# Filler matmuls on the TensorE queue during the attention prologue (warm-up, first projections and first score pass)

A Trainium2 kernel in raw Bass, reviewed for correctness before it was run.

## The reference

~~~python
import numpy as np
import jax
import jax.numpy as jnp
def _softmax(x, axis=-1):
    return jax.nn.softmax(x, axis=axis)
def _gelu(x):
    return jax.nn.gelu(x, approximate=True)
def _silu(x):
    return jax.nn.silu(x)
def _sigmoid(x):
    return jax.nn.sigmoid(x)
def _layernorm(x, axis=-1, eps=1e-05):
    m = jnp.mean(x, axis=axis, keepdims=True)
    v = jnp.var(x, axis=axis, keepdims=True)
    return (x - m) / jnp.sqrt(v + eps)
def _scatter_add(tgt, idx, src, axis=0):
    return tgt.at[idx].add(src)
def _segment_sum(src, seg, n):
    return jax.ops.segment_sum(src, seg, n)
kernel_name = 'mk_flamingo_gated_d1_seqx_r4_9ecc74'
def setup_inputs(seed: int=0):
    np.random.seed(seed)
    _w = jnp.asarray
    def _rec_inputs():
        import jax
        import jax.numpy as jnp
        _rk = jax.random.key(seed)
        x = -0.0002928 + 1 * jax.random.normal(jax.random.fold_in(_rk, 1), (16, 128, 512), jnp.float32)
        _lenS = 128 - jax.random.randint(jax.random.fold_in(_rk, 7), (16,), 0, max(1, 128 // 4) + 1, jnp.int32)
        _lenS2 = 128 - jax.random.randint(jax.random.fold_in(_rk, 8), (16,), 0, max(1, 128 // 4) + 1, jnp.int32)
        _ctx_2048P = jax.random.normal(jax.random.fold_in(_rk, 11), (16, 16, 512), jnp.float32)
        _ctx_2048c = jax.random.dirichlet(jax.random.fold_in(_rk, 511), 0.3 * jnp.ones((16,), jnp.float32), (16, 128))
        _ctx_2048t = jnp.einsum('bsk,bkd->bsd', _ctx_2048c, _ctx_2048P)
        _ctx_2048t = _ctx_2048t * jax.lax.rsqrt(jnp.mean(jnp.square(_ctx_2048t)) + 1e-12) * 0.953939
        ctx_2048 = -1.39393e-06 + 0.999914 * (_ctx_2048t + 0.3 * jax.random.normal(jax.random.fold_in(_rk, 611), (16, 128, 512), jnp.float32))
        _g = jax.random.normal(jax.random.fold_in(_rk, 9001), (2, 1), jnp.float32)
        _g = jnp.sign(_g) * jnp.maximum(jnp.abs(_g), 1.0) + (_g == 0) * 1.0
        g_xattn = _g[0]
        g_ffn = _g[1]
        return (x, ctx_2048, g_xattn, g_ffn)
    x, ctx_2048, g_xattn, g_ffn = _rec_inputs()
    def _L0_xattn_setup():
        import jax, jax.numpy as jnp
        import numpy as np
        N_HEADS = 8
        ROPE_BASE = 10000.0
        def _rope(x, d):
            t = x.shape[2]
            theta = 1.0 / ROPE_BASE ** (jnp.arange(0, d, 2, dtype=jnp.float32) / d)
            idx = jnp.arange(t, dtype=jnp.float32)[:, None] * theta[None, :]
            idx2 = jnp.concatenate([idx, idx], axis=-1)
            cos = jnp.cos(idx2)[None, None, :, :]
            sin = jnp.sin(idx2)[None, None, :, :]
            x_rope, x_pass = (x[..., :d], x[..., d:])
            d2 = d // 2
            neg_half = jnp.concatenate([-x_rope[..., d2:], x_rope[..., :d2]], axis=-1)
            x_rope = x_rope * cos + neg_half * sin
            return jnp.concatenate([x_rope, x_pass], axis=-1)
        def _proj(W, b, x):
            return jnp.einsum('oc,bct->bot', W, x) + b[None, :, None]
        key = jax.random.key(seed)
        ks = jax.random.split(key, 12)
        B, CH, T = (4, 128, 512)
        s = 1.0 / np.sqrt(CH)
        return {'x': jax.random.normal(ks[0], (B, CH, T), jnp.float32), 'c': jax.random.normal(ks[1], (B, CH, T), jnp.float32), 'Wq': jax.random.normal(ks[2], (CH, CH), jnp.float32) * s, 'bq': jax.random.normal(ks[3], (CH,), jnp.float32) * 0.01, 'Wk': jax.random.normal(ks[4], (CH, CH), jnp.float32) * s, 'bk': jax.random.normal(ks[5], (CH,), jnp.float32) * 0.01, 'Wv': jax.random.normal(ks[6], (CH, CH), jnp.float32) * s, 'bv': jax.random.normal(ks[7], (CH,), jnp.float32) * 0.01, 'Wo': jax.random.normal(ks[8], (CH, CH), jnp.float32) * s, 'bo': jax.random.normal(ks[9], (CH,), jnp.float32) * 0.01}
    _L0_xattn_all = _L0_xattn_setup()
    _L0_xattn_in = {k: v for k, v in _L0_xattn_all.items() if k in ('Wq', 'bq', 'Wk', 'bk', 'Wv', 'bv', 'Wo', 'bo')}
    del _L0_xattn_all
    def _L0_ffn_setup():
        import jax, jax.numpy as jnp
        import numpy as np
        _FP4_LUT = jnp.array([0.0, 0.5, 1.0, 1.5, 2.0, 3.0, 4.0, 6.0, -0.0, -0.5, -1.0, -1.5, -2.0, -3.0, -4.0, -6.0], dtype=jnp.float32)
        GROUP_SIZE = 128
        EPS = 1e-06
        def _dequant_fp4(packed_i32, scales_f16, group_size):
            out_f, in_p = packed_i32.shape
            w = packed_i32.astype(jnp.uint32)
            shifts = jnp.arange(8, dtype=jnp.uint32) * 4
            nib = w[:, :, None] >> shifts & jnp.uint32(15)
            vals = _FP4_LUT[nib.astype(jnp.int32)].reshape(out_f, in_p * 8)
            s = scales_f16.astype(jnp.float32).T
            s_full = jnp.repeat(s, group_size, axis=1)
            return vals * s_full
        key = jax.random.key(seed)
        k1, k2, k3, k4, k5 = jax.random.split(key, 5)
        B, S, H, I = (4, 512, 512, 1408)
        x = jax.random.normal(k1, (B, S, H), dtype=jnp.float32)
        gate_up_packed = jax.random.randint(k2, (2 * I, H // 8), 0, 2147483647, dtype=jnp.int32)
        gate_up_scales = jax.random.uniform(k3, (H // GROUP_SIZE, 2 * I), dtype=jnp.float32).astype(jnp.float16)
        down_packed = jax.random.randint(k4, (H, I // 8), 0, 2147483647, dtype=jnp.int32)
        down_scales = jax.random.uniform(k5, (I // GROUP_SIZE, H), dtype=jnp.float32).astype(jnp.float16)
        return {'x': x, 'gate_up_packed': gate_up_packed, 'gate_up_scales': gate_up_scales, 'down_packed': down_packed, 'down_scales': down_scales}
    _L0_ffn_all = _L0_ffn_setup()
    _L0_ffn_in = {k: v for k, v in _L0_ffn_all.items() if k in ('gate_up_packed', 'gate_up_scales', 'down_packed', 'down_scales')}
    del _L0_ffn_all
    return {'x': x, 'ctx_2048': ctx_2048, 'g_xattn': g_xattn, 'g_ffn': g_ffn, 'L0_xattn_Wq': _L0_xattn_in['Wq'], 'L0_xattn_bq': _L0_xattn_in['bq'], 'L0_xattn_Wk': _L0_xattn_in['Wk'], 'L0_xattn_bk': _L0_xattn_in['bk'], 'L0_xattn_Wv': _L0_xattn_in['Wv'], 'L0_xattn_bv': _L0_xattn_in['bv'], 'L0_xattn_Wo': _L0_xattn_in['Wo'], 'L0_xattn_bo': _L0_xattn_in['bo'], 'L0_ffn_gate_up_packed': _L0_ffn_in['gate_up_packed'], 'L0_ffn_gate_up_scales': _L0_ffn_in['gate_up_scales'], 'L0_ffn_down_packed': _L0_ffn_in['down_packed'], 'L0_ffn_down_scales': _L0_ffn_in['down_scales']}
def reference(x, ctx_2048, g_xattn, g_ffn, L0_xattn_Wq, L0_xattn_bq, L0_xattn_Wk, L0_xattn_bk, L0_xattn_Wv, L0_xattn_bv, L0_xattn_Wo, L0_xattn_bo, L0_ffn_gate_up_packed, L0_ffn_gate_up_scales, L0_ffn_down_packed, L0_ffn_down_scales):
    import jax
    import jax.numpy as jnp
    def _L0_xattn_ref(x, c, Wq, bq, Wk, bk, Wv, bv, Wo, bo):
        import jax, jax.numpy as jnp
        import numpy as np
        N_HEADS = 8
        ROPE_BASE = 10000.0
        def _rope(x, d):
            t = x.shape[2]
            theta = 1.0 / ROPE_BASE ** (jnp.arange(0, d, 2, dtype=jnp.float32) / d)
            idx = jnp.arange(t, dtype=jnp.float32)[:, None] * theta[None, :]
            idx2 = jnp.concatenate([idx, idx], axis=-1)
            cos = jnp.cos(idx2)[None, None, :, :]
            sin = jnp.sin(idx2)[None, None, :, :]
            x_rope, x_pass = (x[..., :d], x[..., d:])
            d2 = d // 2
            neg_half = jnp.concatenate([-x_rope[..., d2:], x_rope[..., :d2]], axis=-1)
            x_rope = x_rope * cos + neg_half * sin
            return jnp.concatenate([x_rope, x_pass], axis=-1)
        def _proj(W, b, x):
            return jnp.einsum('oc,bct->bot', W, x) + b[None, :, None]
        b, ch, t_t = x.shape
        t_s = c.shape[2]
        h = N_HEADS
        kc = ch // h
        d_rope = int(kc * 0.5)
        q = _proj(Wq, bq, x)
        k = _proj(Wk, bk, c)
        v = _proj(Wv, bv, c)
        q = q.reshape(b, h, kc, t_t).transpose(0, 1, 3, 2)
        k = k.reshape(b, h, kc, t_s).transpose(0, 1, 3, 2)
        v = v.reshape(b, h, kc, t_s).transpose(0, 1, 3, 2)
        q = _rope(q, d_rope)
        k = _rope(k, d_rope)
        scores = jnp.einsum('bhqd,bhkd->bhqk', q, k) / jnp.sqrt(jnp.float32(kc))
        p_attn = jax.nn.softmax(scores, axis=-1)
        out = jnp.einsum('bhqk,bhkd->bhqd', p_attn, v)
        out = out.transpose(0, 1, 3, 2).reshape(b, ch, t_t)
        return _proj(Wo, bo, out)
    def _L0_ffn_ref(x, gate_up_packed, gate_up_scales, down_packed, down_scales):
        import jax, jax.numpy as jnp
        import numpy as np
        _FP4_LUT = jnp.array([0.0, 0.5, 1.0, 1.5, 2.0, 3.0, 4.0, 6.0, -0.0, -0.5, -1.0, -1.5, -2.0, -3.0, -4.0, -6.0], dtype=jnp.float32)
        GROUP_SIZE = 128
        EPS = 1e-06
        def _dequant_fp4(packed_i32, scales_f16, group_size):
            out_f, in_p = packed_i32.shape
            w = packed_i32.astype(jnp.uint32)
            shifts = jnp.arange(8, dtype=jnp.uint32) * 4
            nib = w[:, :, None] >> shifts & jnp.uint32(15)
            vals = _FP4_LUT[nib.astype(jnp.int32)].reshape(out_f, in_p * 8)
            s = scales_f16.astype(jnp.float32).T
            s_full = jnp.repeat(s, group_size, axis=1)
            return vals * s_full
        I = gate_up_packed.shape[0] // 2
        w_gu = _dequant_fp4(gate_up_packed, gate_up_scales, GROUP_SIZE)
        w_down = _dequant_fp4(down_packed, down_scales, GROUP_SIZE)
        gate_up = jnp.einsum('bsh,oh->bso', x, w_gu)
        gate, up = (gate_up[..., :I], gate_up[..., I:])
        h = jax.nn.silu(gate) * up
        y = jnp.einsum('bsi,hi->bsh', h, w_down)
        rms = jnp.sqrt(jnp.mean(y * y, axis=-1, keepdims=True) + EPS)
        return y / rms
    x = x + jnp.tanh(g_xattn[0]) * _L0_xattn_ref(_layernorm(x, axis=-1), ctx_2048, L0_xattn_Wq, L0_xattn_bq, L0_xattn_Wk, L0_xattn_bk, L0_xattn_Wv, L0_xattn_bv, L0_xattn_Wo, L0_xattn_bo)
    x = x + jnp.tanh(g_ffn[0]) * _L0_ffn_ref(_layernorm(x, axis=-1), L0_ffn_gate_up_packed, L0_ffn_gate_up_scales, L0_ffn_down_packed, L0_ffn_down_scales)
    return x
_drawn_inputs = setup_inputs
def setup_inputs(seed=0):
    import zlib
    import numpy as np
    out = dict(_drawn_inputs(seed))
    spreads = {}
    factors = {'L0_xattn_bq': 24.867, 'L0_xattn_bk': 52.095, 'L0_xattn_bv': 8.0, 'L0_xattn_bo': 8.0}
    for name, (base, spread) in spreads.items():
        noise = np.random.default_rng([zlib.crc32(name.encode()), seed]).standard_normal(out[name].shape)
        drawn = base * np.exp(spread * noise) if base else spread * noise
        out[name] = jnp.asarray(drawn.astype(out[name].dtype))
    for name, factor in factors.items():
        out[name] = (out[name] * factor).astype(out[name].dtype)
    return out
~~~

## The kernel before

This version passed the check below.

Parts that the change does not touch are left out, as marked.

~~~python
from contextlib import ExitStack
import numpy as np
import concourse.bass as bass
from concourse import mybir
ALU = mybir.AluOpType
ACT = mybir.ActivationFunctionType
AXIS_X = mybir.AxisListType.X
F32 = mybir.dt.float32
F32R = mybir.dt.float32r
BF16 = mybir.dt.bfloat16
F16 = mybir.dt.float16
FP8E3 = mybir.dt.float8e3
U32 = mybir.dt.uint32
P = 128
B = 16
T = 512
HEADS = 8
KC = P // HEADS
ROT = KC // 2
KT = T // P
INNER = 1408
IT = INNER // P
GU = 2 * INNER // P
LN_EPS = 1e-5
RMS_EPS = 1e-6
SCORE_SCALE = KC ** -0.5
STACK = 64
MAX_ROWS = 2
DATA_ROWS = 3 * KC
QUAD = 4
QUADS = HEADS // QUAD
PAIRS = HEADS // 2
GROUP = 4
GU_COLS = 2 * INNER
GU_WORDS, DN_WORDS = KT * GU_COLS // 4, IT * T // 4
BIT_STEPS = 3
SCALE_AT, DN_AT, GU_AT = 2, 3, 10
X_GAIN = 2.0 ** 11
SLOTS = 2 * QUADS * KT
SPANS = QUADS * KT
ST_BANKS, S_BANKS = 3, 2
X_TILES, C_TILES, PROBS = 8, 4, 3
MIX_AT, ROT_AT, PASS_AT, V_AT, INVERT_AT = 5, 2, 3, 11, 9
AHEAD_PROJ = 3
IMG_ROWS, K_ROW0 = 102, 49
GROUPS = B // GROUP
FIRST_TURN, TAIL_AT, WARM = 12, 3, 9
BANKS = 4
NT = (B // GROUP) * IT
LAG = 2
H_RING = 3
STATS_AT, EVAC_AT, SQUARE_AT, ROOT_AT, NORM_AT, OUT_AT, TURN_AT = 1, 2, 3, 5, 5, 6, IT - KT
STEP_ROWS = 6
def score_of(slot):
    return slot // KT, slot % KT
def weight_of(slot):
    span, jj = divmod(slot, 2)
    quad, kt = divmod(span, KT)
    return span, quad, kt, jj
def transposed_items():
    items = []
    for n in range(AHEAD_PROJ):
        items += [("rot", n), ("pass", n)]
    items.append(("v", 0))
    for b in range(B):
        for slot in range(SLOTS):
            if slot == V_AT and b + 1 < B:
                items.append(("v", b + 1))
            items += [("weight", b, 2 * slot), ("weight", b, 2 * slot + 1)]
            if slot == ROT_AT and b + AHEAD_PROJ < B:
                items.append(("rot", b + AHEAD_PROJ))
            if slot == PASS_AT and b + AHEAD_PROJ < B:
                items.append(("pass", b + AHEAD_PROJ))
            if slot == MIX_AT and b >= 2:
                items.append(("mix", b - 2))
    items += [("mix", B - 2), ("mix", B - 1)]
    return items
def score_items():
    return [("score", b, slot) for b in range(B) for slot in range(SLOTS)]
ST_NO = {item: n for n, item in enumerate(transposed_items())}
S_NO = {item: n for n, item in enumerate(score_items())}
def feed_forward(nc, ctx, d, keep, tiles):
    sb = lambda name, shape, dt: ctx.enter_context(nc.sbuf_tensor(name, shape, dt))
    sem = lambda name: ctx.enter_context(nc.semaphore(name))
    two = range(2)
    groups = GROUPS
    xg, xn = tiles["xg"], tiles["xn"]
    stats = sb("stats_ffn", [P, GROUP, 6], F32)
    moments = sb("moments_ffn", [P, GROUP, 2], F32)
    rstd = sb("rstd_ffn", [P, 2, GROUP], F32)
    neg_mean = sb("neg_mean_ffn", [P, GROUP], F32)
    x_head, x_rest = tiles["x_head"], tiles["x_rest"]
    parts, pair, gate = tiles["parts"], tiles["pair"], tiles["gate"]
    up, silu, hidden = tiles["up"], tiles["silu"], tiles["hidden"]
    h_head, h_rest = tiles["h_head"], tiles["h_rest"]
    y_sb, y_out = tiles["y_sb"], tiles["y_out"]
    gu_ps, y_ps = tiles["gu_ps"], tiles["y_ps"]
    rms = sb("rms", [P, 4, GROUP], F32)
    xg_in = [sem(f"xg_in{p}") for p in two]
    stat = sem("stat3")
    dev = sem("dev3")
    negated = sem("negated3")
    inv = sem("inv3")
    normed = sem("normed3")
    turned = sem("turned3")
    x_heads = sem("x_heads")
    x_rests = sem("x_rests")
    gate_done = sem("gate_done")
    up_done = sem("up_done")
    gate_read = sem("gate_read")
    up_read = sem("up_read")
    pairs_ok = sem("pairs_ok")
    gate_ok = sem("gate_ok")
    silu_ok = sem("silu_ok")
    hid_ok = sem("hid_ok")
    h_heads = sem("h_heads")
    h_rests = sem("h_rests")
    down = sem("down")
    y_done = sem("y_done")
    y_even = sem("y_even")
    y_odd = sem("y_odd")
    squared = sem("squared")
    meaned = sem("meaned")
    rooted = sem("rooted")
    gains = sem("gains")
    y_ok = sem("y_ok")
    stored = [sem(f"stored3{p}") for p in two]
    gu_sc = keep["gu_sc"]
    gu_vals = keep["gu_bits"][:].bitcast(FP8E3).rearrange("p (k o) -> p k o", k=KT)
    turn_bank = lambda g, k: 0 if g else k
    def store(sp, g):
        for j in range(GROUP):
            sp.wait_ge(y_ok, g * GROUP + j + 1)
            sp.dma_start(d["out"][g * GROUP + j], y_out[g % 2][:, j]).then_inc(stored[g % 2], 16)
    def take_up(dve, T_, k):
        g, t = divmod(T_, IT)
        at = 4 * T_ + k
        dve.wait_ge(up_done, at + 1)
        bank, out, scale = gu_ps[(2 * k + 1) % BANKS], up[T_ % 2], gu_sc[:, k, IT + t:IT + t + 1]
        if k == 0:
            nc.vector.tensor_scalar(out, bank, scale, None, ALU.mult).then_inc(up_read, 1)
        else:
            dve.wait_ge(up_read, at)
            nc.vector.scalar_tensor_tensor(out, bank, scale, out, ALU.mult, ALU.add).then_inc(up_read, 1)
    def join(dve, T_):
        dve.wait_ge(up_read, 4 * T_ + 4)
        dve.wait_ge(silu_ok, T_ + 1)
        nc.vector.tensor_tensor(hidden[T_ % 2], up[T_ % 2], silu[T_ % 2], ALU.mult).then_inc(hid_ok, 1)
    def hidden_rest(dve, T_):
        dve.wait_ge(h_heads, T_ + 1)
        if T_ >= H_RING:
            dve.wait_ge(down, T_ - H_RING + 1)
        nc.vector.tensor_tensor(h_rest[T_ % H_RING], hidden[T_ % 2], h_head[T_ % H_RING].bitcast(F32),
                                ALU.subtract).then_inc(h_rests, 1)
    def statistics(dve, g, j):
        if j == 0 and g < 2:
            dve.wait_ge(xg_in[g], 16)
        elif j == 0:
            dve.wait_ge(keep["x_ok"], (g + 1) * GROUP)
        nc.vector.bn_stats(stats[:, j, :], xg[g][:, j, :]).then_inc(stat, 1)
        dve.wait_ge(stat, 2 * (g * GROUP + j) + 1)
        if g:
            dve.wait_ge(normed, g * GROUP)
        nc.vector.bn_aggr(moments[:, j, :], stats[:, j, :]).then_inc(stat, 1)
    def invert_dev(pool, g):
        pool.wait_ge(stat, (g + 1) * 2 * GROUP)
        nc.gpsimd.tensor_scalar(neg_mean[:], moments[:, :, 0], -1.0, None, ALU.mult).then_inc(negated, 1)
        nc.gpsimd.tensor_scalar(rstd[:, 0, :], moments[:, :, 1], X_GAIN ** -2, LN_EPS * X_GAIN ** -2, ALU.mult, ALU.add).then_inc(dev, 1)
        pool.wait_ge(dev, g + 1)
        nc.gpsimd.tensor_tensor(rstd[:, 1, :], rstd[:, 0, :], keep["power"][:], ALU.pow).then_inc(inv, 1)
    def root(pool, g):
        pool.wait_ge(squared, (g + 1) * GROUP)
        if g:
            pool.wait_ge(gains, g)
        nc.gpsimd.tensor_scalar(rms[:, 1, :], rms[:, 0, :], 1.0 / T, RMS_EPS, ALU.mult, ALU.add).then_inc(meaned, 1)
        pool.wait_ge(meaned, g + 1)
        nc.gpsimd.tensor_tensor(rms[:, 2, :], rms[:, 1, :], keep["power"][:], ALU.pow).then_inc(rooted, 1)
    def last_root(pool, part):
        cols = slice(2 * part, 2 * part + 2)
        pool.wait_ge(squared, (groups - 1) * GROUP + 2 * part + 2)
        pool.wait_ge(gains, groups - 1)
        nc.gpsimd.tensor_scalar(rms[:, 1, cols], rms[:, 0, cols], 1.0 / T, RMS_EPS, ALU.mult, ALU.add).then_inc(meaned, 1)
        pool.wait_ge(meaned, groups + part)
        nc.gpsimd.tensor_tensor(rms[:, 2, cols], rms[:, 1, cols], keep["power"][:, cols], ALU.pow).then_inc(rooted, 1)
    def normalise(engine, ops, g, j):
        engine.wait_ge(negated, g + 1)
        engine.wait_ge(inv, g + 1)
        if g:
            engine.wait_ge(turned, g * KT)
        ops.tensor_scalar(xn[:, j, :], xg[g][:, j, :], neg_mean[:, j:j + 1], rstd[:, 1, j:j + 1],
                          ALU.add, ALU.mult).then_inc(normed, 1)
    def input_rest(dve, g, k):
        dve.wait_ge(x_heads, g * KT + k + 1)
# ... lines 194 to 197 left out
    def wait_y(engine, g, j):
        if j < GROUP - 1:
            engine.wait_ge(y_done, g * (GROUP - 1) + j + 1)
        else:
            engine.wait_ge(down, (g + 1) * IT)
    def copy_y(dve, g, j):
# ... lines 204 to 329 left out
    def turn_inputs(pe, g, k):
# ... lines 331 to 334 left out
        for j in range(GROUP):
            last = nc.tensor.transpose(gu_ps[turn_bank(g, k)][:, j * P:(j + 1) * P], xn[:, j, k * P:(k + 1) * P], keep["ident"][:])
        last.then_inc(turned, 1)
    def gate_up(pe, T_, n):
# ... lines 339 to 344 left out
        elif at >= 2:
            pe.wait_ge(up_read if is_up else gate_read, at - 1)
        if T_ == 0 and n < KT:
            pe.wait_ge(x_rests, n + 1)
        elif t == 0 and n == 0:
            pe.wait_ge(x_rests, (g + 1) * KT)
        for moving, first in ((x_head, True), (x_rest, False)):
            last = nc.tensor.matmul(gu_ps[n % BANKS], gu_vals[:, k, col:col + P], moving[g % 2][:, k],
                                    start=first, stop=not first)
        last.then_inc(up_done if is_up else gate_done, 1)
    def project_down(pe, T_):
        g, t = divmod(T_, IT)
        pe.wait_ge(h_heads, T_ + 1)
        pe.wait_ge(h_rests, T_ + 1)
        for j in range(GROUP):
            if t == 0 and g:
                if j % 2:
                    pe.wait_ge(y_odd, 2 * (g - 1) + j // 2 + 1)
                else:
                    pe.wait_ge(y_even, 2 * (g - 1) + j // 2 + 1)
            cols = slice(j * P, (j + 1) * P)
            for n, (h, w) in enumerate(((h_head, "dn_head"), (h_head, "dn_rest"), (h_rest, "dn_head"))):
                last = nc.tensor.matmul(y_ps[j], h[T_ % H_RING][:, cols], keep[w][:, t, :],
                                        start=(t == 0 and n == 0), stop=(t == IT - 1 and n == 2))
            if t == IT - 1 and j < GROUP - 1:
# ... lines 370 to 376 left out
def attend(nc, d, keep):
    with ExitStack() as ctx:
        sb = lambda name, shape, dt: ctx.enter_context(nc.sbuf_tensor(name, shape, dt))
        ps = lambda name, shape, dt: ctx.enter_context(nc.psum_tensor(name, shape, dt))
        sem = lambda name: ctx.enter_context(nc.semaphore(name))
# ... lines 382 to 402 left out
        v_all = sb("v_all", [P, 2, KT, QUAD, QUADS, 2 * KC], F32)
        v_ones = [v_all[:, p] for p in two]
        probs = [sb(f"probs{n}", [P, QUAD, T], F32) for n in range(PROBS)]
        max_rows = [sb(f"max_rows{h}", [P, 1 + MAX_ROWS, 2 * 2 * KT], F32R) for h in two]
# ... lines 407 to 419 left out
        s_ps = [ps(f"s_ps{r}", [P, 2, T], F32) for r in range(S_BANKS)]
        pv_ps = ps("pv_ps", [P, T], F32)
        gates_in = sem("gates_in")
        weights_in = sem("weights_in")
# ... lines 424 to 434 left out
        ones_set = sem("ones_set")
        values_set = sem("values_set")
        gated = sem("gated")
        scales_ok = sem("scales_ok")
# ... lines 439 to 478 left out
        WEIGHTS, TABLES = 16 * 3, 16 * 2
        PARTS = 16 * 4
        HALF = 16 * 2
# ... lines 482 to 485 left out
        with ExitStack() as attention:
            over = lambda name, shape, dt: attention.enter_context(nc.sbuf_tensor(name, shape, dt))
# ... lines 488 to 494 left out
        ffn = feed_forward(nc, ctx, d, keep, {
# ... lines 496 to 503 left out
            "gu_ps": [s_ps[0][:, 0], s_ps[0][:, 1], s_ps[1][:, 0], s_ps[1][:, 1]],
            "y_ps": [st_ps[0][:], pv_ps[:], st_ps[1][:], st_ps[2][:]],
        })
        with nc.Block() as block:
# ... lines 508 to 558 left out
            def gather_sums(sp, b, h):
                sp.wait_ge(pv_out[h], b + 1)
                if b >= 2:
                    sp.wait_ge(inverse_out, 16 * QUADS * (b - 1))
                first = KC if h == 0 else 0
                sp.dma_start(sums[b % 2][64 * h:64 * h + 64, :], pv_sb[h][b % 2][first:P:2 * KC, :]).then_inc(sums_in[h], 16)
            def merge_quads(sp, b):
# ... lines 566 to 663 left out
                store_max(sp, 0, 0)
                load_half(sp, 1, 0)
                load_max(sp, 0, 0)
                for w in two:
                    store_projection(sp, 2, w)
                load_x(sp, 4)
                for b in range(B):
                    sync_step(sp, b)
                gather_sums(sp, B - 1, 1)
                merge_quads(sp, B - 1)
                sp.wait_ge(pv_done, B * SPANS)
                load_group(sp, 1)
                store_inverse(sp, B - 1)
                load_inverse(sp, B - 1)
                for g in range(GROUPS):
                    ffn["store"](sp, g)
                for stored_p in ffn["stored"]:
                    sp.wait_ge(stored_p, 16 * B // 2)
            def st_bank(pe, item):
                n = ST_NO[item]
                if n >= ST_BANKS:
                    pe.wait_ge(st_read, n - ST_BANKS + 1)
                return st_ps[n % ST_BANKS]
            def s_bank(pe, item):
                n = S_NO[item]
                if n >= S_BANKS:
                    pe.wait_ge(s_read, n - S_BANKS + 1)
                return s_ps[n % S_BANKS]
            def project_rot(pe, n):
                out = st_bank(pe, ("rot", n))
                pe.wait_ge(normed, n + 1)
                pe.wait_ge(c_in[n % C_TILES], 16 * (n // C_TILES + 1))
                for rows, w, x in ((halves[0], wq, xn), (halves[1], wk, ct[n % C_TILES])):
                    last = nc.tensor.matmul(out[rows], w[:, halves[0]], x[:], start=True, stop=True)
                last.then_inc(st_full, 1)
            def project_pass(pe, n):
                out = st_bank(pe, ("pass", n))
                for rows, w, x in ((halves[0], wq, xn), (halves[1], wk, ct[n % C_TILES])):
                    last = nc.tensor.matmul(out[rows], w[:, halves[1]], x[:], start=True, stop=True)
                last.then_inc(st_full, 1)
            def project_v(pe, n):
                out = st_bank(pe, ("v", n))
                for k in range(KT):
                    last = nc.tensor.matmul(out[:, k * P:(k + 1) * P], ct[n % C_TILES][:, k * P:(k + 1) * P], wv[:],
                                            start=True, stop=True)
                last.then_inc(st_full, 1)
            def score(pe, n, slot):
                j, qt = score_of(slot)
                p = n % 2
                if n == 0:
                    if qt == 0:
                        pe.wait_ge(first_in[j], HALF)
                elif slot % (SLOTS // QUADS) == 0:
                    pe.wait_ge(half_in[p][j // 2], HALF * ((n + 1) // 2))
                out = s_bank(pe, ("score", n, slot))
                for odd in two:
                    rows = slice(STACK * odd, STACK * odd + DATA_ROWS)
                    last = nc.tensor.matmul(out[:, odd, :], q_stack[p][rows, j, qt * P:(qt + 1) * P], k_stack[p][rows, j, :],
                                            start=True, stop=True)
                last.then_inc(s_full, 1)
            def weigh(pe, b, slot):
                span, quad, kt, jj = weight_of(slot)
                p, j = b % 2, 2 * quad + jj
                if slot % (SLOTS // QUADS) == 0:
                    pe.wait_ge(max_in[p][quad], 16 * 2 * turn(b))
                for odd in two:
                    rows = slice(STACK * odd, STACK * odd + DATA_ROWS + MAX_ROWS)
                    out = st_bank(pe, ("weight", b, 2 * slot + odd))
                    nc.tensor.matmul(out[:], k_stack[p][rows, j, kt * P:(kt + 1) * P], q_stack[p][rows, j, :],
                                     start=True, stop=True).then_inc(st_full, 1)
            def values(pe, b, span, part):
                quad, kt = divmod(span, KT)
                at = b * SPANS + span
                cols = halves_t[part]
                pe.wait_ge(st_read, ST_NO["weight", b, 4 * span + 3] + 1)
                if kt == 0 and part == 0:
                    if quad == 0:
                        pe.wait_ge(st_read, ST_NO["v", b] + 1)
                        if b == 0:
                            pe.wait_ge(consts, 6)
                        if b:
                            pe.wait_ge(pv_out[1], b)
                    else:
                        pe.wait_ge(pv_out[0], b + 1)
                for j in range(QUAD):
                    last = nc.tensor.matmul(pv_ps[2 * KC * j:2 * KC * (j + 1), cols], v_ones[b % 2][:, kt, j, quad, :],
                                            probs[at % PROBS][:, j, cols], start=(kt == 0 and part == 0), stop=(kt == KT - 1 and part == 1))
                if part == 1:
                    last.then_inc(pv_done, 1)
            def mix(pe, b):
                if b < B - 1:
                    out = st_bank(pe, ("mix", b))[:]
                else:
                    pe.wait_ge(ffn["gate_read"], 4 * TAIL_AT + 3)
                    out = ffn["gu_ps"][0]
                pe.wait_ge(heads_ok, b + 1)
                nc.tensor.matmul(out, wo[:], heads_out[:], start=True, stop=True).then_inc(st_full, 1)
            def tensor_step(pe, b):
                for slot in range(SLOTS):
                    if b + 1 < B:
                        score(pe, b + 1, slot)
                        if slot == V_AT:
                            project_v(pe, b + 1)
                    weigh(pe, b, slot)
                    if slot == ROT_AT and b + AHEAD_PROJ < B:
                        project_rot(pe, b + AHEAD_PROJ)
                    if slot == PASS_AT and b + AHEAD_PROJ < B:
                        project_pass(pe, b + AHEAD_PROJ)
                    if slot == MIX_AT and b >= 2:
                        mix(pe, b - 2)
                    if slot >= 3:
                        values(pe, b, (slot - 3) // 2, (slot - 3) % 2)
                    elif slot == 0 and b:
                        values(pe, b - 1, SPANS - 2, 1)
                    elif b:
                        values(pe, b - 1, SPANS - 1, slot - 1)
                    if b == B - 1 and FIRST_TURN <= slot < FIRST_TURN + KT:
                        if slot == FIRST_TURN:
                            pe.wait_ge(s_read, B * SLOTS)
                        ffn["turn_inputs"](pe, 0, slot - FIRST_TURN)
            def tensor_feed(pe, T_):
                g, t = divmod(T_, IT)
                if T_ < NT:
                    for n in range(2 if T_ == 0 else 0, 2 * KT):
                        if T_ == 0 and n == KT:
                            pe.wait_ge(gu_turned, 2 * BIT_STEPS)
                        if T_ == TAIL_AT + 1 and n == 0:
                            pe.wait_ge(st_read, ST_NO["mix", B - 1] + 1)
                        ffn["gate_up"](pe, T_, n)
                if T_ == 0:
                    mix(pe, B - 2)
                if T_ == TAIL_AT:
                    mix(pe, B - 1)
                if g + 1 < GROUPS and t >= TURN_AT:
                    ffn["turn_inputs"](pe, g + 1, t - TURN_AT)
                if T_ == LAG:
                    pe.wait_ge(dn_rested, IT)
                    pe.wait_ge(st_read, ST_NO["mix", B - 2] + 1)
                    pe.wait_ge(pv_out[1], B)
                if T_ >= LAG:
                    ffn["project_down"](pe, T_ - LAG)
            @block.tensor
            def _(pe):
                pe.wait_ge(values_set, 1)
                ones = v_ones[0].rearrange("p k j q c -> p (k j q c)")
                for _ in range(WARM):
                    nc.tensor.matmul(pv_ps[:, 0:P], ones[:, 0:P], ones[:, 0:P], start=True, stop=True)
                pe.wait_ge(weights_in, WEIGHTS)
                project_rot(pe, 0)
                project_pass(pe, 0)
                for n in (1, 2):
                    project_rot(pe, n)
                    project_pass(pe, n)
                for slot in range(SLOTS):
                    score(pe, 0, slot)
                    if slot == 3:
                        pe.wait_ge(wv_in, 16)
                        project_v(pe, 0)
                    if slot == 5:
                        pe.wait_ge(wo_in, 16 * 4)
                        nc.tensor.matmul(pv_ps[:, 0:1], wo[:], bias_v[:], start=True, stop=True).then_inc(spread, 1)
                    if slot == 6:
                        pe.wait_ge(gates_in, 32)
                        pe.wait_ge(consts, 5)
                        nc.tensor.matmul(pv_ps[:, 2:4], ones_row[:], gate_in[:], start=True, stop=True).then_inc(spread, 1)
                for b in range(B):
                    tensor_step(pe, b)
                pe.wait_ge(gu_turned, BIT_STEPS)
                for n in two:
                    ffn["gate_up"](pe, 0, n)
                values(pe, B - 1, SPANS - 2, 1)
                for part in two:
                    values(pe, B - 1, SPANS - 1, part)
                for T_ in range(NT + LAG):
                    tensor_feed(pe, T_)
            def bias_half(act, n, w):
                item = ST_NO[("rot", "pass")[w], n]
                act.wait_ge(st_full, item + 1)
                if n >= 2:
                    act.wait_ge(rests[w], n - 1)
                nc.scalar.activation(proj[n % 2][:, w], st_ps[item % ST_BANKS][:], ACT.Identity, bias=bias[:, w:w + 1],
                                     scale=scale[:]).then_inc(st_read, 1)
            def exponential(act, b, tile):
                item = ST_NO["weight", b, tile]
                span, odd = tile // 4, tile % 2
                at = b * SPANS + span
                act.wait_ge(st_full, item + 1)
                if tile % 4 == 0 and at >= PROBS:
                    act.wait_ge(pv_done, at - PROBS + 1)
                nc.scalar.activation(probs[at % PROBS][:, tile % 4, :], st_ps[item % ST_BANKS][:], ACT.Exp).then_inc(st_read, 1)
            def values_out(act, b, h):
                act.wait_ge(pv_done, b * SPANS + (h + 1) * KT)
                if b >= 2:
                    act.wait_ge(heads_ok, b - 1)
                nc.scalar.activation(pv_sb[h][b % 2], pv_ps[:], ACT.Copy).then_inc(pv_out[h], 1)
            def take_v(act, n):
                item = ST_NO["v", n]
                act.wait_ge(st_full, item + 1)
                if n == 0:
                    act.wait_ge(values_set, 2)
                if n >= 2:
                    act.wait_ge(pv_done, (n - 1) * SPANS)
                out = v_ones[n % 2].rearrange("p k j q (a c) -> p (k j) (q a) c", a=2)[:, :, 0:4:3, :]
                nc.scalar.activation(out, st_ps[item % ST_BANKS][:].rearrange("p (x q c) -> p x q c", q=QUADS, c=KC), ACT.Copy).then_inc(st_read, 1)
            def gate(act, b):
                item = ST_NO["mix", b]
                act.wait_ge(st_full, item + 1)
                if b:
                    act.wait_ge(x_ok, b)
                else:
                    act.wait_ge(consts, 6)
                bank = st_ps[item % ST_BANKS][:] if b < B - 1 else ffn["gu_ps"][0]
                nc.scalar.activation(attn[:], bank, ACT.Identity, bias=gate_bias[:],
                                     scale=keep["gates"][:, 0:1]).then_inc(st_read, 1)
            def scalar_step(act, b):
                for slot in range(SLOTS):
                    if slot == 3 and b:
                        values_out(act, b - 1, 1)
                    if slot == 11:
                        values_out(act, b, 0)
                    if slot == V_AT and b + 1 < B:
                        take_v(act, b + 1)
                    for odd in two:
                        exponential(act, b, 2 * slot + odd)
                    if slot == ROT_AT and b + AHEAD_PROJ < B:
                        bias_half(act, b + AHEAD_PROJ, 0)
                    if slot == PASS_AT and b + AHEAD_PROJ < B:
                        bias_half(act, b + AHEAD_PROJ, 1)
                    if slot == MIX_AT and b >= 2:
                        gate(act, b - 2)
            @block.scalar
            def _(act):
                nc.scalar.preload_act_table_set("exp_and_others")
                act.dma_start(wv[:], d["wvT"]).then_inc(wv_in, 16)
                for n, name in enumerate(("g_xattn", "g_ffn")):
                    act.dma_start(gate_in[:, n:n + 1], d[name].rearrange("(a n) -> a n", a=1)).then_inc(gates_in, 16)
                act.wait_ge(consts, 4)
                for n in range(AHEAD_PROJ):
                    if n == 1:
                        store_head(act, 0, 1)
                    bias_half(act, n, 0)
                    bias_half(act, n, 1)
                    if n == 0:
                        for out, name in ((wo, "woT"), (keep["ident"], "ident")):
                            act.dma_start(out[:], d[name]).then_inc(wo_in, 16)
                        for out, name in ((bias_v, "bv"), (bias_o, "bo")):
                            act.dma_start(out[:], d[name].rearrange("(p a) -> p a", a=1)).then_inc(wo_in, 16)
                        act.dma_start(gu_sc16[:], d["gate_up_scales"]).then_inc(scales_in, 16)
                take_v(act, 0)
                act.wait_ge(spread, 2)
                nc.scalar.activation(keep["gates"][:], pv_ps[:, 2:4], ACT.Tanh).then_inc(gated, 1)
                for b in range(B):
                    scalar_step(act, b)
                nc.scalar.preload_act_table_set("silu_and_others")
                values_out(act, B - 1, 1)
                act.wait_ge(scales_ok, 2)
                for T_ in range(NT + 1):
                    ffn["scalar_step"](act, T_)
                    if T_ == 0:
                        gate(act, B - 2)
                    if T_ == TAIL_AT:
                        gate(act, B - 1)
                    if T_ == IT - KT - 1:
                        act.wait_ge(heads_ok, B)
                ffn["last_squares"](act)
            def rotate(engine, ops, n):
                engine.wait_ge(st_read, ST_NO["pass", n] + 1)
                if n:
                    engine.wait_ge(rotated[1], n)
                tile = proj[n % 2]
                ops.tensor_tensor(cross[:], tile[:], sin[:], ALU.mult).then_inc(crossed, 1)
                engine.wait_ge(crossed, n + 1)
                ops.tensor_tensor(tile[:], tile[:], cos[:].unsqueeze(1).to_broadcast([P, 2, T]), ALU.mult).then_inc(cosine, 1)
                engine.wait_ge(cosine, n + 1)
            def split(engine, ops, n, w):
                tile = proj[n % 2][:, w]
                ops.tensor_tensor(tile, tile, cross[:, 1 - w], ALU.add).then_inc(rotated[w], 1)
                engine.wait_ge(rotated[w], n + 1)
                if n:
                    engine.wait_ge(stored[w], PARTS * n)
                ops.tensor_copy(split_head[:, w], tile).then_inc(heads[w], 1)
                engine.wait_ge(heads[w], n + 1)
                ops.tensor_tensor(split_rest[:, w], tile, split_head[:, w].bitcast(F32), ALU.subtract).then_inc(rests[w], 1)
            def inverse_dev(pool, n):
                pool.wait_ge(stat, n * 2 + 2)
                if n:
                    pool.wait_ge(normed, n)
                nc.gpsimd.tensor_scalar(variance[:], moments[:, 1:2], LN_EPS, None, ALU.add).then_inc(guarded, 1)
                pool.wait_ge(guarded, n + 1)
                if n == 0:
                    pool.wait_ge(power_set, 1)
                nc.gpsimd.tensor_tensor(rstd[:], variance[:], power[:, 0:1], ALU.pow).then_inc(dev, 1)
            def normalise(engine, ops, n):
                engine.wait_ge(dev, n + 1)
                engine.wait_ge(negated, n + 1)
                if n:
                    engine.wait_ge(st_full, ST_NO["pass", n - 1] + 1)
                ops.tensor_scalar(xn[:], xt[n % X_TILES], neg_mean[:], rstd[:], ALU.add, ALU.mult).then_inc(normed, 1)
            def scale_heads(engine, ops, b):
                engine.wait_ge(inverse_in, 16 * (b + 1))
                if b:
# ... lines 965 to 1000 left out
            def turn_max(dve, n, h):
                dve.wait_ge(s_read, S_NO["score", n, (h + 1) * SLOTS // QUADS - 1] + 1)
                plain = max_rows[h][:].bitcast(F32)
                nc.vector.tensor_reduce(max_rows[h][:, 1], plain[:, 0].rearrange("p (i a) -> p i a", a=1), AXIS_X, ALU.max,
                                        negate=True).then_inc(max_head[h], 1)
                dve.wait_ge(max_head[h], n + 1)
                with nc.allow_low_precision(reason="two addends, rounded once to the row that the product reads"):
                    nc.vector.tensor_reduce(max_rows[h][:, 2], plain[:, 0:2].rearrange("p r i -> p i r"), AXIS_X, ALU.add,
                                            negate=True).then_inc(max_rest[h], 1)
                dve.wait_ge(max_rest[h], n + 1)
                if n:
# ... lines 1012 to 1017 left out
            def turn_nibbles(dve, words, step, at, done, turned):
# ... lines 1019 to 1021 left out
                elif step == 1:
                    dve.wait_ge(turned, done + 1)
                    nc.vector.tensor_scalar(magnitude[:, 0:at.stop - at.start], words[:, at], 0x70707070, 1, ALU.bitwise_and,
                                            ALU.logical_shift_right).then_inc(turned, 1)
                else:
                    dve.wait_ge(turned, done + 2)
                    nc.vector.scalar_tensor_tensor(words[:, at], words[:, at], 0x80808080, magnitude[:, 0:at.stop - at.start],
# ... lines 1029 to 1050 left out
            def _(dve):
                for tile in v_ones:
                    nc.vector.memset(tile, 1.0).then_inc(values_set, 1)
                nc.vector.memset(scale[halves[0], :], SCORE_SCALE).then_inc(consts, 1)
                nc.vector.memset(scale[halves[1], :], 1.0).then_inc(consts, 1)
# ... lines 1056 to 1076 left out
                dve.wait_ge(gated, 1)
                nc.vector.scalar_tensor_tensor(gate_bias[:], pv_ps[:, 0:1], bias_o[:], keep["gates"][:, 0:1], ALU.add,
                                               ALU.mult).then_inc(consts, 1)
                for b in range(B - 1):
# ... lines 1081 to 1156 left out
def build(nc, d):
    with ExitStack() as ctx:
        sb = lambda name, shape, dt: ctx.enter_context(nc.sbuf_tensor(name, shape, dt))
        keep = {
# ... lines 1161 to 1165 left out
            "x_stored": [ctx.enter_context(nc.semaphore(f"x_stored{p}")) for p in range(2)],
            "x_ok": ctx.enter_context(nc.semaphore("x_ok")),
            "gates": sb("gates", [P, 2], F32),
            "power": sb("power", [P, GROUP], F32),
            "image": nc.dram_tensor("image", [B, IMG_ROWS, HEADS, T], F32).ap(),
            "max_dram": nc.dram_tensor("max_scratch", [B, QUADS, MAX_ROWS, 2, 2 * KT, P], F32).ap(),
            "inv_dram": nc.dram_tensor("inverse_scratch", [B, QUAD, QUADS, T], F32).ap(),
            "x_dram": nc.dram_tensor("x_scratch", [X_TILES, P, T], F32).ap(),
        }
        attend(nc, d, keep)
def kernel(**inputs):
# ... lines 1177 to 1182 left out
    cos, sin = table(np.cos(angle), 1.0), table(np.sin(angle), 0.0)
    lane = lambda w, c: w * ROT // 2 + c if c < ROT // 2 else ROT // 2 + w * ROT // 2 + c
    order = np.array([[(2 * j + odd) * KC + lane(w, c) for c in range(ROT) for odd in range(2) for j in range(PAIRS)]
                      for w in range(2)]).reshape(P)
# ... lines 1187 to 1206 left out
    d = {name: nc.dram_tensor(name + "_dram", v.shape, mybir.dt.from_np(v.dtype), kind="ExternalInput").ap()
         for name, v in arrays.items()}
    d["out"] = nc.dram_tensor("out_dram", (B, P, T), F32, kind="ExternalOutput").ap()
# ... lines 1210 to 1213 left out
~~~

## The change

The prologue leaves TensorE waiting for normalised inputs, DMA round trips and score readers, so its clock can fall back to the slow state. The change issues extra matmuls of constant ones: twenty before the second projection, two before the score loop, and one after each score slot from 7 to 15. They read the second value buffer, which still holds only ones, and write columns 128 to 319 of `pv_ps`, which hold nothing needed. An added wait on `values_set` makes sure that the buffer has been filled first.

~~~diff
--- before.py
+++ after.py
@@ -44,8 +44,9 @@
 AHEAD_PROJ = 3
 IMG_ROWS, K_ROW0 = 102, 49
 GROUPS = B // GROUP
 FIRST_TURN, TAIL_AT, WARM = 12, 3, 9
+HOLD_LONG, HOLD_COLS = 20, 192
 BANKS = 4
 NT = (B // GROUP) * IT
 LAG = 2
 H_RING = 3
@@ -805,18 +806,28 @@
             @block.tensor
             def _(pe):
                 pe.wait_ge(values_set, 1)
                 ones = v_ones[0].rearrange("p k j q c -> p (k j q c)")
+                still = v_ones[1].rearrange("p k j q c -> p (k j q c)")
+                def hold():
+                    nc.tensor.matmul(pv_ps[:, P:P + HOLD_COLS], still[:, 0:P], still[:, 0:HOLD_COLS], start=True, stop=True)
                 for _ in range(WARM):
                     nc.tensor.matmul(pv_ps[:, 0:P], ones[:, 0:P], ones[:, 0:P], start=True, stop=True)
                 pe.wait_ge(weights_in, WEIGHTS)
                 project_rot(pe, 0)
                 project_pass(pe, 0)
+                pe.wait_ge(values_set, 2)
                 for n in (1, 2):
+                    for _ in range(HOLD_LONG if n == 1 else 0):
+                        hold()
                     project_rot(pe, n)
                     project_pass(pe, n)
+                for _ in range(2):
+                    hold()
                 for slot in range(SLOTS):
                     score(pe, 0, slot)
+                    if slot > 6:
+                        hold()
                     if slot == 3:
                         pe.wait_ge(wv_in, 16)
                         project_v(pe, 0)
                     if slot == 5:
~~~

## The check

The check is the build for the chip, then a run in the instruction-level simulator with its race detector on. The run must end, and the outputs must be finite and agree with the reference within bounds. The ways it can end:

A. it passes
B. a data race: two accesses to the same memory (SBUF, PSUM or DRAM) that nothing orders, a PSUM bank conflict among them
C. a semaphore race: a wait that different increments can meet, or an increment or clear that is not ordered with a wait and can change what the wait sees
D. deadlock or hang: instructions wait on each other for ever, whether the build finds the cycle, the simulator stops, or the run times out
E. NaN or inf turns up in an output or on the way
F. wrong values: finite, but they differ from the reference by more than the check allows
G. a read of memory that was never written or still holds another tile's data, or an access out of bounds
H. the build refuses the kernel: no space, an operand or instruction that the hardware rules do not allow, or a check of the builder such as low-precision accumulation
I. the chip stops the program with an error

## The review, before the run

**What is new.** `hold()` reads `v_ones[1]` and writes `pv_ps[:, P:P + HOLD_COLS]`, columns 128..319, with `start=True, stop=True`. It is issued 20 + 2 + 9 = 31 times. It carries no increment, and the one new wait is `pe.wait_ge(values_set, 2)`.

**Operand `v_ones[1]`.** DVE's `nc.vector.memset(tile, 1.0).then_inc(values_set, 1)` runs once per buffer, and 2 is awaited before the first hold, so nothing is read unwritten. The next writer is `take_v(act, 1)`. It waits for `st_full` of `("v", 1)`, which TensorE raises in `tensor_step(0)`, after every hold in its queue. The warm-up matmuls have the same relation to `take_v(act, 0)` and passed. Safe. `v_ones[0]` would not have been, since `take_v(act, 0)` may rewrite it after slot 3.

**Shapes.** Each buffer has 4·4·2·32 = 1024 columns, so 0:128 and 0:192 fit. The output ends at column 320 of 512, inside one bank. Both operands are F32, as in the warm-up.

**Counts and deadlock.** `values_set` reaches 2 from memsets at the head of the DVE program, before DVE waits on anything from TensorE. No `st_full`, `s_full` or `spread` count moves, so `ST_NO` and `S_NO` still hold.

**Accumulation bits.** A hold clears the written bits of the bank and sets columns 128..319, but it keeps the data. The first `values` call of a batch uses `start=(kt == 0 and part == 0)` on each 32-partition group. That clears the whole bank there, so the part-1 columns are overwritten, not added to. Stale 128.0 sums cannot leak in. Columns 0 and 2:4 keep their values, because holds do not address them.

**Bank `pv_ps` against its other engines.** The 22 holds before the score loop are harmless, since no other engine uses the bank yet. At slot 5 TensorE writes `pv_ps[:, 0:1]`, and at slot 6 `pv_ps[:, 2:4]`, raising `spread` to 2. Two reads follow:
- ScalarE: `act.wait_ge(spread, 2)`, then Tanh from `pv_ps[:, 2:4]`, raising `gated`.
- VectorE: `dve.wait_ge(gated, 1)`, then `gate_bias` from `pv_ps[:, 0:1]`, raising `consts` to 6.

Before the change, the next TensorE write to this bank was `values(pe, 0, 0, 0)`, guarded by `pe.wait_ge(consts, 6)`. Every bank access was ordered.

The new `if slot > 6: hold()` puts nine writes between the slot-6 matmul and that guard. Slot 7 waits only in `s_bank` for `s_read >= 6`. Slots 8 and 12 add `first_in[2]` and `first_in[3]`, which are filled by DMA. None of these shown waits implies `gated` or `consts` 6. So the hold of slot 7 is unordered with the Tanh read. The hold of slot 15 follows score 15's `s_full` increment, so even a VectorE program that reads all sixteen scores before `gate_bias` does not order it.

The columns are disjoint, but that is not the rule. The Trainium skill's "PSUM — Partial Sum Buffer" says that accesses by different engines must be kept apart per bank and 32-partition quadrant, and that a TensorE write against a read at other columns of that bank still collides. A hold covers all 128 partitions, so all four quadrants are shared.

**Remaining doubt.** By timing, Tanh on two columns is short and TensorE is probably waiting for a score reader at slot 7, so real overlap may be rare. A checker that compares bytes, or only actual overlap in time, would let this pass. One that asks for ordering per bank would not.

**Least trust:** `if slot > 6: hold()` against the ScalarE and VectorE reads of `pv_ps[:, 0:4]`.

**Chances:** A 0.32, B 0.59, C 0.01, D 0.02, E 0.01, F 0.02, G 0.01, H 0.01, I 0.01.

Forecast: B

## The result

The version failed with a data race.

~~~text
PsumBankConflict: PSUM bank conflict (core 0): PE WRITE(pv_ps) and the earlier Activation READ(pv_ps) both use PSUM bank 7, partitions 0-31, and nothing orders them: the earlier instruction is Activation instruction #19 and engine PE is only synchronized with Activation instructions through #15. Two engines may not access one 2048-byte PSUM bank within the same 32-partition quadrant at the same time, reads included and whether or not their bytes overlap (here partitions 0-127 on Activation and 0-127 on PE): the bank is one single-ported RAM per partition and the hardware does not arbitrate. On trn2 the NEFF runs to completion and NRT reports TRAINIUM_NC_ERROR_TYPE_PSUM_COLLISION (NRT_EXEC_COMPLETED_WITH_ERR, code 1004), a colliding read can return corrupted data and a colliding Activation or DVE write is mostly dropped; measured for every pairing of a PE write, an Activation read or write and a DVE read or write in one block, clean across quadrants and across banks. Order the two with a semaphore wait, or put them on different banks. (neuron-cc's scheduler fences such pairs, in a pass concourse does not run; Tile serializes the accesses to each PSUM bank.)
Prior Instruction I-6273 : ACT Activation wait:S[spread]>=2 out=[dt.float32@gates_set:[[2, 128], [1, 2]]] in=[dt.float32@pv_ps_set+2:[[512, 128], [1, 2]], 0, 1, 0] func=ActivationFunctionType.Tanh  update:S[gated]++1
Current Instruction I-1069 :  PE Matmult out=[dt.float32@pv_ps_set+128:[[512, 128], [1, 192]]] in=[dt.float32@v_all_set+1024:[[2048, 128], [1, 192]], dt.float32@v_all_set+1024:[[2048, 128], [1, 128]]] start_tensor_calc=True stop_tensor_calc=True tile_size=(128, 128) tile_position=(0, 0) 
~~~

## The repair

A later version passed the same check. Against the failing version:

~~~diff
--- before.py
+++ after.py
@@ -39,19 +39,19 @@
 SLOTS = 2 * QUADS * KT
 SPANS = QUADS * KT
 ST_BANKS, S_BANKS = 3, 2
 X_TILES, C_TILES, PROBS = 8, 4, 3
 MIX_AT, ROT_AT, PASS_AT, V_AT, INVERT_AT = 5, 2, 3, 11, 9
 AHEAD_PROJ = 3
 IMG_ROWS, K_ROW0 = 102, 49
 GROUPS = B // GROUP
 FIRST_TURN, TAIL_AT, WARM = 12, 3, 9
-HOLD_LONG, HOLD_COLS = 20, 192
+HOLD_LONG, HOLD_SHORT, HOLD_COLS = 20, 5, 192
 BANKS = 4
 NT = (B // GROUP) * IT
 LAG = 2
 H_RING = 3
 STATS_AT, EVAC_AT, SQUARE_AT, ROOT_AT, NORM_AT, OUT_AT, TURN_AT = 1, 2, 3, 5, 5, 6, IT - KT
 STEP_ROWS = 6
 def score_of(slot):
     return slot // KT, slot % KT
 def weight_of(slot):
@@ -802,37 +802,38 @@
                     pe.wait_ge(st_read, ST_NO["mix", B - 2] + 1)
                     pe.wait_ge(pv_out[1], B)
                 if T_ >= LAG:
                     ffn["project_down"](pe, T_ - LAG)
             @block.tensor
             def _(pe):
                 pe.wait_ge(values_set, 1)
                 ones = v_ones[0].rearrange("p k j q c -> p (k j q c)")
                 still = v_ones[1].rearrange("p k j q c -> p (k j q c)")
-                def hold():
-                    nc.tensor.matmul(pv_ps[:, P:P + HOLD_COLS], still[:, 0:P], still[:, 0:HOLD_COLS], start=True, stop=True)
+                def hold(bank):
+                    nc.tensor.matmul(bank[:, 0:HOLD_COLS], still[:, 0:P], still[:, 0:HOLD_COLS], start=True, stop=True)
                 for _ in range(WARM):
                     nc.tensor.matmul(pv_ps[:, 0:P], ones[:, 0:P], ones[:, 0:P], start=True, stop=True)
                 pe.wait_ge(weights_in, WEIGHTS)
                 project_rot(pe, 0)
                 project_pass(pe, 0)
                 pe.wait_ge(values_set, 2)
                 for n in (1, 2):
                     for _ in range(HOLD_LONG if n == 1 else 0):
-                        hold()
+                        hold(pv_ps)
                     project_rot(pe, n)
                     project_pass(pe, n)
-                for _ in range(2):
-                    hold()
+                for _ in range(HOLD_SHORT):
+                    hold(pv_ps)
+                pe.wait_ge(st_read, ST_NO["rot", 2] + 1)
                 for slot in range(SLOTS):
                     score(pe, 0, slot)
-                    if slot > 6:
-                        hold()
+                    if slot not in (3, 5, 6):
+                        hold(st_ps[ST_NO["rot", 2] % ST_BANKS])
                     if slot == 3:
                         pe.wait_ge(wv_in, 16)
                         project_v(pe, 0)
                     if slot == 5:
                         pe.wait_ge(wo_in, 16 * 4)
                         nc.tensor.matmul(pv_ps[:, 0:1], wo[:], bias_v[:], start=True, stop=True).then_inc(spread, 1)
                     if slot == 6:
                         pe.wait_ge(gates_in, 32)
                         pe.wait_ge(consts, 5)
~~~

## Which parts matter

Each of these was run through the same check:

- only the part of the repair at lines 48 to 48 (from `HOLD_LONG, HOLD_COLS = 20, 192`) of the failing version: failed with a data race, as before

## Why

**The fault.** The lines at fault are `if slot > 6:` and `hold()` in the batch-0 score loop, together with the output of `hold()`, `pv_ps[:, P:P + HOLD_COLS]`. They put nine TensorE writes, after slots 7 to 15, into a bank that ScalarE has just been told to read.

The order in the code is this:
- At slot 5 TensorE writes `pv_ps[:, 0:1]`. At slot 6 it writes `pv_ps[:, 2:4]`, which brings `spread` to 2.
- ScalarE passes `act.wait_ge(spread, 2)` and runs the Tanh on `pv_ps[:, 2:4]`, which raises `gated`.
- TensorE goes on to slot 7. `s_bank` asks only for `s_read` of 7 - 2 + 1 = 6. Then the hold writes columns 128 to 319 of the same bank on all 128 partitions.

In the code shown, no wait of TensorE between slot 6 and the last of the nine holds requires the Tanh to have finished. In the earlier version `pe.wait_ge(consts, 6)` in `values` stood before the next write to the bank, so the bank was safe. The holds come ahead of it.

**The numbers in the message.** TensorE's last wait on ScalarE's `st_read` before these holds is in `project_v(pe, 0)` at slot 3. `("v", 0)` is item 6, so the wait is `st_read` >= 6 - 3 + 1 = 4, met by `bias_half` for n = 1, w = 1. ScalarE then runs two `bias_half` calls for n = 2, `take_v(act, 0)` and the Tanh, so the Tanh is the fourth activation after that point. This agrees with "#19" against "through #15" if the tool numbers these activations consecutively, which is not shown.

Disjoint columns do not help, because the conflict is by bank and quadrant.

**The repair.** Three parts of the change to the tensor block work together:
- `hold(bank)` takes its bank as an argument.
- Inside the score loop the holds go to `st_ps[ST_NO["rot", 2] % ST_BANKS]`, that is 4 % 3 = bank tile 1, and no longer to `pv_ps`.
- `pe.wait_ge(st_read, ST_NO["rot", 2] + 1)` waits for `st_read` >= 5, so ScalarE has finished reading item 4 from that bank. Without it TensorE is sure only of `st_read` >= 3 at slot 0, from `("pass", 2)`. A hold could then overwrite the rotary projection before it was read (not run).

The next user of that bank is item 7, `("weight", 0, 0)`. TensorE writes it later in its own queue with `start=True`, and ScalarE reads it only after its `st_full`. By the code shown this is a cure: `pv_ps` again has no write between slot 6 and `consts` 6, and the new bank is ordered on both sides.

The new constant `HOLD_SHORT` alone failed as before, as an unused constant must. Raising the holds before the loop from 2 to 5 has no part in the cure by the code, since no other engine is released to read `pv_ps` before `spread` rises. The slot list `not in (3, 5, 6)` adds holds in slots 0, 1, 2 and 4; it paces the fillers and does not order them.

**Not settled.** The nine holds have identical operands, so the message does not say which one it caught. The tool names only the Tanh. No wait in the code shown orders the VectorE read of `pv_ps[:, 0:1]` for `gate_bias` against the holds either, but the VectorE lines that read the scores are left out and no run reports it. The tensor-block edits were not run separately. Waiting for `consts` 6 before the holds would also order both reads (not run); whether it could deadlock depends on VectorE lines left out above.

## On a chip

It can do harm: the Trainium skill's "PSUM — Partial Sum Buffer" says that a TensorE write overlapping a ScalarE read in one bank and quadrant raises `PSUM_COLLISION`, ends the run with status 1004 and can corrupt the read, disjoint columns included. Here the read feeds `gates`, whose first column scales every attention output in `gate`. Whether the two overlap in time on a chip is not shown by any run.

## The review in hindsight

The review forecast B, which is right, and named the reported pair: the holds in the score loop against the Tanh read of `pv_ps[:, 2:4]`. The deciding step was to find the old guard, `pe.wait_ge(consts, 6)`, and see that nine writes now came before it. It then went through the waits of slots 7, 8 and 12 and found that "None of these shown waits implies `gated` or `consts` 6." It also applied the rule per bank and quadrant rather than per column.

One gap is real but did not affect the outcome. It did not list the last `st_read` wait before the holds, `st_read` >= 4 in `project_v(pe, 0)` at slot 3. Counting ScalarE's activations from there to the Tanh would have added that, by `st_read`, TensorE is sure of ScalarE only up to the fourth activation before the Tanh. The 0.32 left on A rested on a checker that compares bytes or overlap in time, although the review itself had stated the bank rule.

## What to carry to other kernels

When filler work is added to an engine's queue, treat its output as a full access to the PSUM bank. List every other engine that touches that bank, and find the wait that orders each one against the filler's position in the queue. A guard that stands before the next real write does not cover writes inserted ahead of it, and unused columns do not make a bank free. If the filler moves to another bank, find the last read of that bank and wait for it too.
